# A change to a kernel

A Trainium2 kernel in Tile for eight cores. Each change is traced through the code before it is run; then its result is given, and at the end why.

## The inputs

From the reference program:

~~~python
kernel_name = 'mk_seq_preln_d1_jaxref_r8_290538'
~~~

The reference program's inputs, by name, type and shape, before any split over the cores:

~~~text
L0_attn_x: bfloat16 [4, 1024, 128]
L0_attn_wq: bfloat16 [128, 128]
L0_attn_wk: bfloat16 [128, 128]
L0_attn_wv: bfloat16 [128, 128]
L0_attn_wo: bfloat16 [128, 128]
L0_attn_bo: bfloat16 [128]
L0_ffn_router_w: bfloat16 [8, 128]
L0_ffn_w1: bfloat16 [8, 256, 128]
L0_ffn_b1: bfloat16 [8, 256]
L0_ffn_w2: bfloat16 [8, 128, 256]
L0_ffn_b2: bfloat16 [8, 128]
~~~

## The kernel

This version passes the check below.

~~~python
from concourse import mybir, bass
from concourse.replica_groups import get_cc_xor_peer_info
BF = mybir.dt.bfloat16
F32 = mybir.dt.float32
ACT = mybir.ActivationFunctionType
ALU = mybir.AluOpType
ENG = mybir.EngineType
def input_shard_spec():
    return {"L0_attn_x": (("core_a", "core_b"), None, None)}
def kernel(tc, ins, outs):
    nc = tc.nc
    out = outs[0]
    x = ins["L0_attn_x"]
    mult, add, sub, vmax, vmin = ALU.mult, ALU.add, ALU.subtract, ALU.max, ALU.min
    peh = nc.tensor.partition_id() % 2
    dvh = nc.vector.partition_id() % 2
    poh = nc.gpsimd.partition_id() % 2
    with (
        tc.sbuf_pool(name="const", bufs=1) as cp,
        tc.sbuf_pool(name="work", bufs=1) as wp,
        tc.sbuf_pool(name="gel", bufs=5) as gp,
        tc.psum_pool(name="psm", bufs=1) as pm,
    ):
        ov = out.rearrange("b s h -> (b s) h").rearrange("(r p j) h -> p r (j h)", r=8, p=128)
        every = wp.tile([128, 2, 8, 256], BF, name="every")
        ob = wp.tile([128, 2, 256], BF, name="ob")
        w1T = wp.tile([128, 16, 128], BF, name="w1T")
        w2T = wp.tile([128, 16, 128], BF, name="w2T")
        xm = wp.tile([128, 512], BF, name="xm")
        cB = wp.tile([128, 512], BF, name="cB")
        at = wp.tile([128, 512], BF, name="at")
        wT = wp.tile([128, 3, 128], BF, name="wT")
        cx = wp.tile([128, 32, 16], BF, name="cx")
        rdyn = wp.tile([128, 2], BF, name="rdyn")
        rdyn2 = wp.tile([128, 2], BF, name="rdyn2")
        order_region = tc.manual_schedule(engines={ENG.PE, ENG.DVE, ENG.Activation, ENG.Pool})
        order_region.__enter__()
        with tc.psum_pool(name="psa", bufs=1) as pa:
            xa = wp.tile([128, 8, 128], BF, name="xa")
            xv = x[0, :, :].rearrange("(g p j) h -> p g j h", g=2, j=4)
            wn = wp.tile([128, 4, 128], BF, name="wn")
            nc.sync.dma_start(out=xa[:].rearrange("p (g j) h -> p g j h", g=2), in_=xv)
            nc.scalar.dma_start(out=wn[:, 0, :], in_=ins["L0_attn_wk"][:, :])
            nc.scalar.add_instruction(mybir.InstLoadActFuncSet(
                name=nc.get_next_instruction_name(), act_func_set_id=6,
                engine=ENG.Activation, ins=[], outs=[]))
            for i, n in ((1, "wq"), (2, "wv"), (3, "wo")):
                nc.sync.dma_start(out=wn[:, i, :], in_=ins["L0_attn_" + n][:, :])
            w1n = wp.tile([128, 16, 128], BF, name="w1n")
            nc.sync.dma_start(out=w1n[:], in_=ins["L0_ffn_w1"][:, :, :].rearrange("e (q c) h -> (e q) c h", c=16))
            b1 = wp.tile([128, 16], BF, name="b1")
            nc.sync.dma_start(out=b1[:], in_=ins["L0_ffn_b1"][:, :].rearrange("e (q c) -> (e q) c", c=16))
            bo_col = wp.tile([128, 1], BF, name="bo_col")
            nc.sync.dma_start(out=bo_col[:], in_=ins["L0_attn_bo"][:].rearrange("(p o) -> p o", o=1))
            w2n = wp.tile([128, 8, 256], BF, name="w2n")
            rwn = wp.tile([128, 128], BF, name="rwn")
            nc.vector.memset(rwn[:], 0.0)
            nc.sync.dma_start(out=rwn[0:8, :], in_=ins["L0_ffn_router_w"][:, :])
            b2n = wp.tile([128, 128], BF, name="b2n")
            nc.vector.memset(b2n[:], 0.0)
            nc.sync.dma_start(out=b2n[0:8, :], in_=ins["L0_ffn_b2"][:, :])
            nc.sync.dma_start(out=w2n[:], in_=ins["L0_ffn_w2"][:, :, :].rearrange("e h f -> h e f"))
            bo_z = wp.tile([128, 128], BF, name="bo_z")
            nc.vector.memset(bo_z[:], 0.0)
            nc.sync.dma_start(out=bo_z[0:1, :], in_=ins["L0_attn_bo"][:].rearrange("(o p) -> o p", o=1))
            ones = cp.tile([128, 256], BF, name="ones")
            nc.vector.memset(ones[:], 1.0)
            mean = cp.tile([128, 1], BF, name="mean")
            nc.vector.memset(mean[:], 1.0 / 128)
            eps5 = cp.tile([128, 1], F32, name="eps5")
            nc.vector.memset(eps5[:], 1e-5)
            eps6 = cp.tile([128, 1], F32, name="eps6")
            nc.vector.memset(eps6[:], 1e-6)
            onesz = cp.tile([128, 128], BF, name="onesz")
            nc.vector.memset(onesz[:], 1.0)
            nc.vector.memset(onesz[:, 0:1], 0.0)
            ksb = wp.tile([128, 176], BF, name="ksb")
            nc.vector.memset(ksb[:], 0.0)
            e0 = cp.tile([128, 128], BF, name="e0")
            def diagm(name, off, dia, n=128, eng=None):
                t = cp.tile([n, n], BF, name=name)
                (eng or nc.gpsimd).memset(t[:], off)
                def fin():
                    nc.gpsimd.affine_select(out=t[:], in_=t[:], compare_op=ALU.not_equal, fill=dia,
                                            base=0, pattern=[[-1, n]], channel_multiplier=1)
                return t, fin
            def band(t, n, width, chan):
                nc.gpsimd.affine_select(out=t[:], in_=t[:], compare_op=ALU.is_ge, fill=0.0,
                                        base=0, pattern=[[1, n]], channel_multiplier=-chan)
                nc.gpsimd.affine_select(out=t[:], in_=t[:], compare_op=ALU.is_ge, fill=0.0,
                                        base=width - 1, pattern=[[-1, n]], channel_multiplier=chan)
            ident, f_ident = diagm("ident", 0.0, 1.0)
            f_ident()
            cen, f_cen = diagm("cen", -1.0 / 128, 127.0 / 128, eng=nc.vector)
            nident, f_nident = diagm("nident", 0.0, -1.0, eng=nc.vector)
            m16 = cp.tile([128, 16], BF, name="m16")
            nc.vector.memset(m16[:], 1.0)
            nc.vector.memset(rdyn[:, bass.ds(dvh, 1)], 0.0)
            selD = cp.tile([128, 512], BF, name="selD")
            selE = cp.tile([128, 128], BF, name="selE")
            f_cen()
            f_nident()
            nc.gpsimd.memset(rdyn2[:, bass.ds(poh, 1)], 0.0)
            nc.gpsimd.affine_select(out=m16[:], in_=m16[:], compare_op=ALU.is_ge, fill=0.0,
                                    base=0, pattern=[[-8, 16]], channel_multiplier=1)
            nc.gpsimd.affine_select(out=m16[:], in_=m16[:], compare_op=ALU.is_ge, fill=0.0,
                                    base=7, pattern=[[8, 16]], channel_multiplier=-1)
            mask = cp.tile([128, 16, 8], BF, name="mask")
            nc.gpsimd.tensor_copy(out=mask[:], in_=m16[:].unsqueeze(2).to_broadcast([128, 16, 8]))
            maskf = mask[:].rearrange("p a b -> p (a b)")
            nc.gpsimd.memset(selE[:], 1.0 / 16)
            band(selE, 128, 16, 16)
            nc.gpsimd.memset(selD[:], 1.0)
            wu = pm.tile([128, 256], F32, name="wu", tag="o1")
            def warm(n):
                for _ in range(n):
                    nc.tensor.matmul(wu[:], ones[:, 0:128], ones[:], start=True, stop=True)
            nc.tensor.matmul(wu[:, 0:128], ones[:, 0:128], ones[:, bass.ds(peh * 128, 128)], start=True, stop=True)
            warm(5)
            def nudge():
                nc.tensor.matmul(wu[:, 0:64], ones[:, 0:128], ones[:, 0:64], start=True, stop=True)
            st = wp.tile([128, 8, 6], F32, name="st")
            mv = wp.tile([128, 8, 2], F32, name="mv")
            lv = wp.tile([128, 8], F32, name="lv")
            rs = wp.tile([128, 8], F32, name="rs")
            def loc(h, j):
                return bass.ds(h * 4 + j, 1) if j < 4 else bass.ds((1 - h) * 4 + j - 4, 1)
            def stats(g):
                def ag(j):
                    nc.vector.bn_aggr(out=mv[:, j, :], in_=st[:, j, :])
                for i in range(4):
                    j = 4 * g + i
                    nc.vector.bn_stats(out=st[:, j, :], in_=xa[:, loc(dvh, j), :].rearrange("p a b -> p (a b)"))
                    if i:
                        ag(j - 1)
                ag(4 * g + 3)
            def rstd(g):
                s = slice(4 * g, 4 * g + 4)
                nc.scalar.activation(out=lv[:, s], in_=mv[:, s, 1], func=ACT.Ln, bias=eps5[:], scale=1.0)
                nc.scalar.activation(out=rs[:, s], in_=lv[:, s], func=ACT.Exp, scale=-0.5)
            xT = wp.tile([128, 2, 512], BF, name="xT")
            xTps = []
            def xtrans(g):
                t = pa.tile([128, 512], BF, name="xTp", tag=f"c{g}")
                for i in range(4):
                    nc.tensor.transpose(t[:, i * 128:(i + 1) * 128],
                                        xa[:, loc(peh, 4 * g + i), :].rearrange("p a b -> p (a b)"), ident[:])
                xTps.append(t)
            krs = []
            def kraw(g):
                kp = pa.tile([128, 4, 128], F32, name="kp", tag=f"c{2 + g}")
                for i in range(4):
                    nc.tensor.matmul(kp[:, i, :], xT[:, g, i * 128:(i + 1) * 128], wT[:, 0, :], start=True, stop=True)
                krs.append(kp)
            xs = wp.tile([128, 8, 128], BF, name="xs")
            w10 = wp.tile([128, 16], BF, name="w10")
            def xscale(g):
                h4 = poh * 4 if g == 0 else (1 - poh) * 4
                s4 = slice(4 * g, 4 * g + 4)
                nc.gpsimd.tensor_tensor(out=xs[:, s4, :], in0=xa[:, bass.ds(h4, 4), :],
                                        in1=rs[:, s4].unsqueeze(2).to_broadcast([128, 4, 128]), op=mult)
            ks = wp.tile([128, 2, 512], BF, name="ks")
            ke = wp.tile([128, 2, 512], BF, name="ke")
            kA = wp.tile([128, 8, 128], BF, name="kA")
            kB = wp.tile([128, 8, 128], BF, name="kB")
            def kscale(g):
                nc.vector.tensor_tensor(out=ks[:, g, :].rearrange("p (a b) -> p a b", a=4), in0=krs[g][:],
                                        in1=rs[:, 4 * g:4 * g + 4].unsqueeze(2).to_broadcast([128, 4, 128]), op=mult)
            def kexp(g):
                nc.scalar.activation(out=ke[:, g, :], in_=ks[:, g, :], func=ACT.Exp)
            def flat(t, g):
                return t[:, 4 * g:4 * g + 4, :].rearrange("p a b -> p (a b)")
            def krelu(g):
                nc.vector.tensor_scalar(out=flat(kB, g), in0=ks[:, g, :], scalar1=0.0, scalar2=None, op0=vmax)
            def kmin(g):
                nc.vector.tensor_scalar(out=flat(kA, g), in0=ke[:, g, :], scalar1=1.0, scalar2=None, op0=vmin)
            def gmm(g, src, first=False, last=False):
                for j in range(4 * g, 4 * g + 4):
                    f, l = first and j % 4 == 0, last and j % 4 == 3
                    nc.tensor.matmul(ksm, src[:, j, :], ones[:, 0:1], start=f, stop=l, skip_group_check=True)
                    nc.tensor.matmul(gT, xs[:, j, :], src[:, j, :], start=f, stop=l, skip_group_check=True)
            w1p = {}
            def w1trans(g, tag):
                t = pm.tile([128, 4, 128], F32, name="w1p", tag=tag)
                for i in range(4):
                    c = 4 * g + i
                    nc.tensor.matmul(t[:, i, :], w1n[:, c, :], ident[:], start=True, stop=False)
                    nc.tensor.matmul(t[:, i, :], w10[:, c:c + 1].to_broadcast([128, 128]), nident[:], start=False, stop=True)
                w1p[g] = t
            def w1evac(g):
                nc.scalar.copy(out=w1T[:, 4 * g:4 * g + 4, :], in_=w1p[g][:])
            def w2trans(g, pool, tag):
                t = pool.tile([128, 8, 128], BF, name="w2p", tag=tag)
                for i in range(8):
                    nc.tensor.transpose(t[:, i, :], w2n[:, :, 8 * g + i::16], ident[:])
                return t
            def w2evac(g, t, lo_=0, hi_=8):
                nc.vector.tensor_copy(out=w2T[:, 8 * g + lo_:8 * g + hi_, :], in_=t[:, lo_:hi_, :])
            wTp = pm.tile([128, 4, 128], BF, name="wTp", tag="o0")
            wTr = wp.tile([128, 4, 128], BF, name="wTr")
            stats(0)
            stats(1)
            nc.tensor.transpose(wTp[:, 0, :], wn[:, 0, :], ident[:])
            nc.scalar.copy(out=wTr[:, 0, :], in_=wTp[:, 0, :])
            xtrans(0)
            nudge()
            nc.scalar.copy(out=xT[:, 0, :], in_=xTps[0][:])
            wkc = pm.tile([128, 128], F32, name="wkc", tag="m0")
            nc.tensor.matmul(wkc[:], cen[:], wTr[:, 0, :], start=True, stop=True)
            nudge()
            nc.scalar.copy(out=wT[:, 0, :], in_=wkc[:])
            rstd(0)
            xscale(0)
            xtrans(1)
            nc.scalar.copy(out=xT[:, 1, :], in_=xTps[1][:])
            warm(1)
            kraw(0)
            for i in (1, 2, 3):
                nc.tensor.transpose(wTp[:, i, :], wn[:, i, :], ident[:])
            rstd(1)
            nc.scalar.copy(out=wTr[:, 1:4, :], in_=wTp[:, 1:4, :])
            nc.gpsimd.tensor_copy(out=w10[:], in_=w1n[:, :, 0])
            nc.gpsimd.tensor_tensor(out=w1n[:, :, 0], in0=b1[:], in1=w10[:], op=add)
            xscale(1)
            nc.gpsimd.memset(e0[:], 0.0)
            nc.gpsimd.memset(e0[:, 0:1], 1.0 / 128)
            band(selD, 512, 8, 8)
            hident, f_hident = diagm("hident", 0.0, 0.5)
            f_hident()
            kscale(0)
            warm(1)
            kraw(1)
            kexp(0)
            krelu(0)
            x2s = []
            for a in (0, 1):
                s = slice(a * 256, (a + 1) * 256)
                x2 = pa.tile([128, 256], F32, name="x2", tag=f"c{a}")
                nc.tensor.matmul(x2[:], cen[:], bo_col[:].to_broadcast([128, 256]), start=True, stop=False)
                nc.tensor.matmul(x2[:], cen[:], xT[:, 0, s], start=False, stop=False)
                x2s.append(x2)
            xsTp = pa.tile([128, 512], BF, name="xsTp", tag="c2")
            for j in range(4):
                nc.tensor.transpose(xsTp[:, j * 128:(j + 1) * 128], xs[:, j, :], ident[:])
            rwT = wp.tile([128, 8], BF, name="rwT")
            rwc = wp.tile([128, 2, 8], BF, name="rwc")
            rwm = wp.tile([128, 2, 8], BF, name="rwm")
            wocT = wp.tile([128, 128], BF, name="wocT")
            b2e = wp.tile([128, 128], BF, name="b2e")
            misc = pm.tile([128, 280], F32, name="misc", tag="o0")
            wqc = pm.tile([128, 2, 128], F32, name="wqc", tag="m1")
            nc.tensor.matmul(misc[:, 256:264], rwn[:], ident[:, 0:8], start=True, stop=True)
            nc.tensor.matmul(wqc[:].rearrange("p a b -> p (a b)"), cen[:],
                             wTr[:, 1:3, :].rearrange("p a b -> p (a b)"), start=True, stop=True)
            nc.scalar.copy(out=rwT[:], in_=misc[:, 256:264])
            nc.scalar.copy(out=wT[:, 1:3, :], in_=wqc[:])
            gtk = pm.tile([128, 129], F32, name="gT", tag="m0")
            gT, ksm = gtk[:, 0:128], gtk[:, 128:129]
            kscale(1)
            gmm(0, kB, first=True)
            kexp(1)
            xsT = wp.tile([128, 512], BF, name="xsT")
            nc.vector.tensor_copy(out=xsT[:], in_=xsTp[:])
            nc.tensor.matmul(misc[:, 264:272], cen[:], rwT[:], start=True, stop=True)
            w1trans(0, "o1")
            nc.scalar.copy(out=rwc[:, 0, :], in_=misc[:, 264:272])
            krelu(1)
            kmin(0)
            qps = []
            for a in (0, 1):
                qp = pa.tile([128, 256], F32, name="qp", tag=f"c{3 - a}")
                nc.tensor.matmul(qp[:], wT[:, 1, :], xsT[:, a * 256:(a + 1) * 256], start=True, stop=True)
                qps.append(qp)
            qe = wp.tile([128, 512], BF, name="qe")
            qm = wp.tile([128, 512], BF, name="qm")
            qf = wp.tile([128, 512], BF, name="qf")
            for a in (0, 1):
                s = slice(a * 256, (a + 1) * 256)
                nc.scalar.activation(out=qe[:, s], in_=qps[a][:], func=ACT.Exp)
            def qmin(a):
                s = slice(a * 256, (a + 1) * 256)
                nc.vector.tensor_scalar(out=qm[:, s], in0=qe[:, s], scalar1=1.0, scalar2=None, op0=vmin)
            def qsum(a):
                s = slice(a * 256, (a + 1) * 256)
                nc.vector.scalar_tensor_tensor(out=qf[:, s], in0=qps[a][:], scalar=0.0, in1=qm[:, s], op0=vmax, op1=add)
            gmm(1, kB)
            gmm(0, kA)
            w1evac(0)
            kmin(1)
            nc.vector.tensor_tensor(out=rwc[:, 1, :], in0=misc[:, 264:272], in1=rwc[:, 0, :], op=sub)
            gmm(1, kA, last=True)
            for i in (0, 1):
                nc.tensor.matmul(misc[:, 272:280], wn[:, 3, :], rwc[:, i, :], start=(i == 0), stop=(i == 1))
            nc.tensor.matmul(misc[:, 0:128], wn[:, 3, :], cen[:], start=True, stop=True)
            nc.tensor.matmul(misc[:, 128:256], selE[:], b2n[:], start=True, stop=True)
            nc.scalar.copy(out=wocT[:], in_=misc[:, 0:128])
            nc.scalar.copy(out=rwm[:, 0, :], in_=misc[:, 272:280])
            nc.scalar.copy(out=b2e[:], in_=misc[:, 128:256])
            w1trans(1, "o1")
            gTs = wp.tile([128, 128], BF, name="gTs")
            qmin(0)
            qsum(0)
            qmin(1)
            nc.vector.tensor_tensor(out=ksb[:, 48:64], in0=m16[:], in1=ksm.to_broadcast([128, 16]), op=mult)
            nc.vector.tensor_copy(out=gTs[:], in_=gT)
            qsum(1)
            kvp = pm.tile([128, 128], F32, name="kvp", tag="m1")
            nc.tensor.matmul(kvp[:], gTs[:], wT[:, 2, :], start=True, stop=True)
            den = pm.tile([128, 128], F32, name="den", tag="m0")
            for j in range(4):
                nc.tensor.matmul(den[:], ksb[:, 48 - 16 * j:176 - 16 * j], qf[:, j * 128:(j + 1) * 128],
                                 start=(j == 0), stop=(j == 3))
            kvb = wp.tile([128, 128], BF, name="kvb")
            nc.vector.tensor_tensor(out=kvb[:], in0=kvp[:], in1=maskf, op=mult)
            nc.vector.tensor_tensor(out=rwm[:, 1, :], in0=misc[:, 272:280], in1=rwm[:, 0, :], op=sub)
            lnd = wp.tile([128, 128], F32, name="lnd")
            rden = wp.tile([128, 128], BF, name="rden")
            nc.scalar.activation(out=lnd[:], in_=den[:], func=ACT.Ln, bias=eps6[:], scale=1.0)
            nc.scalar.activation(out=rden[:], in_=lnd[:], func=ACT.Exp, scale=-1.0)
            nums = wp.tile([128, 512], F32, name="nums")
            nps = []
            for a in (0, 1):
                num = pa.tile([128, 256], F32, name="num", tag="c2") if a == 0 else pm.tile([128, 256], F32, name="num", tag="m1")
                nc.tensor.matmul(num[:], kvb[:], qf[:, a * 256:(a + 1) * 256], start=True, stop=True)
                nps.append(num)
            w2a = w2trans(0, pm, "o0")
            nc.vector.tensor_copy(out=nums[:, 0:256], in_=nps[0][:])
            nc.scalar.copy(out=nums[:, 256:512], in_=nps[1][:])
            rdb = pa.tile([128, 512], F32, name="rdb", tag="c3")
            for j in range(4):
                nc.tensor.matmul(rdb[:, j * 128:(j + 1) * 128], selD[:, j * 128:(j + 1) * 128], rden[:], start=True, stop=True)
            w2evac(0, w2a, 0, 4)
            w1evac(1)
            w1trans(2, "m1")
            w1evac(2)
            for a in (0, 1):
                s = slice(a * 256, (a + 1) * 256)
                nc.vector.tensor_tensor(out=at[:, s], in0=rdb[:, s], in1=nums[:, s], op=mult)
            w2evac(0, w2a, 4, 8)
            sq = wp.tile([128, 512], BF, name="sq")
            hi = wp.tile([128, 512], BF, name="hi")
            lg = pm.tile([128, 4, 8], F32, name="lg", tag="m0")
            for a in (0, 1):
                s = slice(a * 256, (a + 1) * 256)
                nc.tensor.matmul(x2s[a][:], wocT[:], at[:, s], start=False, stop=True)
                nc.scalar.activation(out=sq[:, s], in_=x2s[a][:], func=ACT.Square)
                nc.vector.tensor_copy(out=hi[:, s], in_=x2s[a][:])
                nc.gpsimd.memset(hi[0:1, s], 1.0)
            for j in range(4):
                sj = slice(j * 128, (j + 1) * 128)
                for i in (0, 1):
                    nc.tensor.matmul(lg[:, j, 0:8], bo_col[:].to_broadcast([128, 128]), rwc[:, i, :], start=(i == 0), stop=False)
                    nc.tensor.matmul(lg[:, j, 0:8], xT[:, 0, sj], rwc[:, i, :], start=False, stop=False)
                    nc.tensor.matmul(lg[:, j, 0:8], at[:, sj], rwm[:, i, :], start=False, stop=(i == 1))
            ops = {}
            def opinit(qs, tag):
                n = 128 * len(qs)
                op = pm.tile([128, n], F32, name="op", tag=tag)
                nc.tensor.matmul(op[:], ident[:], xa[:, bass.ds(peh * 4 + qs[0], len(qs)), :].rearrange("p a b -> p (a b)"),
                                 start=True, stop=False, skip_group_check=True)
                nc.tensor.matmul(op[:], ones[:, 0:128], bo_z[:].unsqueeze(1).to_broadcast([128, len(qs), 128]),
                                 start=False, stop=False, skip_group_check=True)
                for i, q in enumerate(qs):
                    ops[q] = op[:, i * 128:(i + 1) * 128]
                    nc.tensor.matmul(ops[q], at[:, q * 128:(q + 1) * 128], wTr[:, 3, :], start=False, stop=False, skip_group_check=True)
                return op
            lv2 = wp.tile([128, 4], F32, name="lv2")
            r2 = wp.tile([128, 4], F32, name="r2")
            vr = pm.tile([128, 4], F32, name="vr", tag="m1")
            for j in range(4):
                nc.tensor.matmul(vr[:, j:j + 1], sq[:, j * 128:(j + 1) * 128], mean[:], start=True, stop=True)
            nc.scalar.activation(out=lv2[:], in_=vr[:], func=ACT.Ln, bias=eps5[:], scale=1.0)
            nc.scalar.activation(out=r2[:], in_=lv2[:], func=ACT.Exp, scale=-0.5)
            nc.scalar.add_instruction(mybir.InstLoadActFuncSet(
                name=nc.get_next_instruction_name(), act_func_set_id=10,
                engine=ENG.Activation, ins=[], outs=[]))
            w1trans(3, "o1")
            w2b = w2trans(1, pm, "o0")
            dg = wp.tile([128, 4, 128], BF, name="dg")
            ls = wp.tile([128, 4, 8], F32, name="ls")
            mx = wp.tile([128, 4, 8], F32, name="mx")
            ms = wp.tile([128, 4], F32, name="ms")
            gsel = wp.tile([128, 4, 8], F32, name="gsel")
            lz = wp.tile([128, 4, 8], F32, name="lz")
            th = wp.tile([128, 4, 8], F32, name="th")
            for j in range(4):
                nc.vector.max(out=mx[:, j, :], in_=lg[:, j, :])
            nc.vector.tensor_tensor(out=gsel[:], in0=lg[:], in1=mx[:, :, 1:2].to_broadcast([128, 4, 8]), op=ALU.is_ge)
            nc.vector.tensor_tensor(out=ms[:], in0=mx[:, :, 0], in1=mx[:, :, 1], op=add)
            nc.vector.tensor_scalar(out=dg[:, 0, :], in0=ident[:], scalar1=r2[:, 0:1], scalar2=None, op0=mult)
            nc.vector.tensor_scalar(out=dg[:, 1, :], in0=ident[:], scalar1=r2[:, 1:2], scalar2=None, op0=mult)
            nc.vector.scalar_tensor_tensor(out=ls[:], in0=lg[:], scalar=2.0,
                                           in1=ms[:].unsqueeze(2).to_broadcast([128, 4, 8]), op0=mult, op1=sub)
            def router_th():
                nc.vector.tensor_tensor(out=lz[:], in0=ls[:], in1=r2[:].unsqueeze(2).to_broadcast([128, 4, 8]), op=mult)
                nc.scalar.activation(out=th[:], in_=lz[:], func=ACT.Tanh, scale=0.5)
            def router_tail(a):
                s2 = slice(2 * a, 2 * a + 2)
                nc.vector.scalar_tensor_tensor(
                    out=cx[:, 16 * a:16 * a + 16, :],
                    in0=th[:, s2, :].rearrange("p a b -> p (a b)").unsqueeze(2).to_broadcast([128, 16, 16]),
                    scalar=1.0,
                    in1=gsel[:, s2, :].rearrange("p a b -> p (a b)").unsqueeze(2).to_broadcast([128, 16, 16]),
                    op0=add, op1=mult)
            def router_cb(a):
                cBp = pm.tile([128, 256], F32, name="cBp", tag="m1")
                for i in (0, 1):
                    j = 2 * a + i
                    nc.tensor.matmul(cBp[:, i * 128:(i + 1) * 128],
                                     cx[:, 8 * j:8 * j + 8, :].rearrange("p a b -> p (a b)"), hident[:],
                                     start=True, stop=True)
                return cBp
            def router_ev(a, cBp):
                nc.vector.tensor_copy(out=cB[:, a * 256:(a + 1) * 256], in_=cBp[:])
            def dgm(j):
                nc.vector.tensor_scalar(out=dg[:, j, :], in0=ident[:], scalar1=r2[:, j:j + 1], scalar2=None, op0=mult)
            def rbm(rb, js):
                n = 128 * len(js)
                nc.tensor.matmul(rb[:, 0:n], e0[:], ones[:, 0:n], start=True, stop=False, skip_group_check=True)
                for i, j in enumerate(js):
                    nc.tensor.matmul(rb[:, i * 128:(i + 1) * 128], onesz[:], dg[:, j, :], start=False,
                                     stop=(i == len(js) - 1), skip_group_check=True)
            def xmm(rb, js):
                n = 128 * len(js)
                s = slice(128 * js[0], 128 * js[0] + n)
                nc.vector.tensor_tensor(out=xm[:, s], in0=rb[:, 0:n], in1=hi[:, s], op=mult)
            rb0 = pa.tile([128, 256], F32, name="rb0", tag="c3")
            rb1 = pm.tile([128, 128], F32, name="rb1", tag="m1")
            rbm(rb0, (0,))
            rbm(rb1, (1,))
            xmm(rb0, (0,))
            xmm(rb1, (1,))
            router_th()
        with tc.psum_pool(name="psh", bufs=2, reuse_waits="tile") as ph:
            hps = {}
            def fill(i):
                qd, hh = order[i]
                hp = ph.tile([128, 8, 128], F32, name="hp", tag="hp")
                for c in range(8):
                    nc.tensor.matmul(hp[:, c, :], w1T[:, 8 * hh + c, :], xm[:, qd * 128:(qd + 1) * 128], start=True, stop=True)
                hps[i] = hp
            def opb2(qs):
                for q in qs:
                    nc.tensor.matmul(ops[q], cB[:, q * 128:(q + 1) * 128], b2e[:], start=False, stop=False, skip_group_check=True)
            ges, gss = {}, {}
            def gelu(i, p=(0, 8)):
                if p[0] == 0:
                    ges[i] = gp.tile([128, 8, 128], BF, name="ge_")
                nc.scalar.activation(out=ges[i][:, p[0]:p[1], :], in_=hps[i][:, p[0]:p[1], :], func=ACT.Gelu)
            def scale(i, p, eng):
                qd = order[i][0]
                if p[0] == 0:
                    gss[i] = gp.tile([128, 8, 128], BF, name="gs")
                n = p[1] - p[0]
                eng.tensor_tensor(out=gss[i][:, p[0]:p[1], :], in0=ges[i][:, p[0]:p[1], :],
                                  in1=cB[:, qd * 128:(qd + 1) * 128].unsqueeze(1).to_broadcast([128, n, 128]), op=mult)
            def scales(i):
                scale(i, (0, 6), nc.vector)
                scale(i, (6, 8), nc.gpsimd)
            def down(i, p=(0, 8)):
                qd, hh = order[i]
                for c in range(*p):
                    nc.tensor.matmul(ops[qd], gss[i][:, c, :], w2T[:, 8 * hh + c, :], start=False,
                                     stop=(hh == 1 and c == 7), skip_group_check=True)
            order = [(0, 0), (1, 0), (0, 1), (1, 1), (2, 0), (2, 1), (3, 0), (3, 1)]
            fill(0)
            gelu(0, (0, 4))
            gelu(0, (4, 8))
            nc.vector.tensor_copy(out=w1T[:, 12:16, :], in_=w1p[3][:])
            fill(1)
            gelu(1)
            router_tail(0)
            cBp = {}
            cBp[0] = router_cb(0)
            dgm(2)
            dgm(3)
            router_ev(0, cBp[0])
            op01 = opinit((0, 1), "o1")
            fill(2)
            gelu(2)
            scales(0)
            rb2 = pm.tile([128, 256], F32, name="rb2", tag="m1")
            rbm(rb2, (2, 3))
            xmm(rb2, (2, 3))
            down(0)
            scales(1)
            w2evac(1, w2b)
            fill(3)
            gelu(3)
            router_tail(1)
            down(1)
            opb2((0, 1))
            scales(2)
            cBp[1] = router_cb(1)
            router_ev(1, cBp[1])
            fill(4)
            gelu(4)
            down(2)
            scales(3)
            fill(5)
            gelu(5)
            opinit((2,), "o0")
            opinit((3,), "m0")
            down(3, (0, 4))
            scales(4)
            fill(6)
            gelu(6)
            down(3, (4, 8))
            nc.vector.tensor_copy(out=ob[:, 0, :], in_=op01[:])
            opb2((2, 3))
            down(4, (0, 4))
            scales(5)
            fill(7)
            gelu(7, (0, 4))
            gelu(7, (4, 8))
            down(4, (4, 8))
            down(5)
            scales(6)
            scale(7, (0, 4), nc.vector)
            nc.scalar.copy(out=ob[:, 1, 0:128], in_=ops[2])
            down(6)
            scale(7, (4, 6), nc.vector)
            scale(7, (6, 8), nc.vector)
            down(7)
            nc.vector.tensor_copy(out=ob[:, 1, 128:256], in_=ops[3])
        order_region.__exit__(None, None, None)
        with tc.collective(replica_groups=[list(range(8))], shared_outs=[every[:]], sems=4) as cc:
            for arm in tc.SwitchCoreId([ENG.Pool, ENG.SP], n=128):
                r = arm.logical % 8
                base = arm.logical - r
                def nsem(ranks):
                    return sum(bin(get_cc_xor_peer_info(base + k, k).peer_dma_mask).count("1") for k in ranks)
                if r == 0:
                    cc.wait_entry_barrier(synchronizes=[every[:]])
                    nc.sync.dma_start(out=ov[:, 0, 0:256], in_=ob[:, 0, :])
                    cc.wait_inc(cc.sems[0], nsem(range(1, 8)), acquire=[every[:, 0]])
                    nc.sync.dma_start(out=ov[:, 1:8, 0:256], in_=every[:, 0, 1:8, :])
                    nc.sync.dma_start(out=ov[:, 0, 256:512], in_=ob[:, 1, :])
                    cc.wait_inc(cc.sems[1], nsem(range(1, 8)), acquire=[every[:, 1, :, 0:128]])
                    cc.wait_inc(cc.sems[2], nsem((2, 4, 6)), acquire=[every[:, 1, 2:8:2, 128:256]])
                    nc.sync.dma_start(out=ov[:, 2:8:2, 256:512], in_=every[:, 1, 2:8:2, :])
                    cc.wait_inc(cc.sems[3], nsem((1, 3, 5, 7)), acquire=[every[:, 1, 1:8:2, 128:256]])
                    nc.sync.dma_start(out=ov[:, 1:8:2, 256:512], in_=every[:, 1, 1:8:2, :])
                else:
                    info = get_cc_xor_peer_info(arm.logical, r)
                    for sem, a, lo_, hi_ in ((0, 0, 0, 256), (1, 1, 0, 128), (2 + r % 2, 1, 128, 256)):
                        cc.remote_dma(every[:, a, r, lo_:hi_], ob[:, a, lo_:hi_], remote_sem=cc.sems[sem], pid=info.peer_pid,
                                      routing_id=info.peer_routing_id, dma_engine_mask=info.peer_dma_mask)
~~~

## The check

Each version is built for the chip and then run in the instruction-level simulator with its race detector on. The run must end, and the outputs must be finite and agree with the reference within bounds. A version can fail by a data race, a semaphore race, a deadlock, NaN or inf, wrong values, a read of memory that it has not written, or a refusal by the build. The simulator fills memory that was never written with NaN and refuses most reads of bytes that still belong to an earlier tile. Tile gives a tile its slot at its first write; tiles of one tag take their slots in the order in which the code first writes them, while other ready work may be reordered; a deadlock over slots is found when the kernel is built.

## Change 1, to the kernel above

~~~diff
--- before.py
+++ after.py
@@ -36,10 +36,11 @@
         order_region = tc.manual_schedule(engines={ENG.PE, ENG.DVE, ENG.Activation, ENG.Pool})
         order_region.__enter__()
         with tc.psum_pool(name="psa", bufs=1) as pa:
-            xa = wp.tile([128, 8, 128], BF, name="xa")
+            xq = [wp.tile([128, 4, 128], BF, name=f"xq{k}") for k in (0, 1)]
             xv = x[0, :, :].rearrange("(g p j) h -> p g j h", g=2, j=4)
             wn = wp.tile([128, 4, 128], BF, name="wn")
-            nc.sync.dma_start(out=xa[:].rearrange("p (g j) h -> p g j h", g=2), in_=xv)
+            for k in (0, 1):
+                nc.sync.dma_start(out=xq[k][:].rearrange("p (g j) h -> p g j h", g=2), in_=xv[:, :, 2 * k:2 * k + 2, :])
             nc.scalar.dma_start(out=wn[:, 0, :], in_=ins["L0_attn_wk"][:, :])
             nc.scalar.add_instruction(mybir.InstLoadActFuncSet(
                 name=nc.get_next_instruction_name(), act_func_set_id=6,
@@ -116,21 +117,22 @@
                 for _ in range(n):
                     nc.tensor.matmul(wu[:], ones[:, 0:128], ones[:], start=True, stop=True)
             nc.tensor.matmul(wu[:, 0:128], ones[:, 0:128], ones[:, bass.ds(peh * 128, 128)], start=True, stop=True)
-            warm(5)
+            warm(2)
             def nudge():
                 nc.tensor.matmul(wu[:, 0:64], ones[:, 0:128], ones[:, 0:64], start=True, stop=True)
             st = wp.tile([128, 8, 6], F32, name="st")
             mv = wp.tile([128, 8, 2], F32, name="mv")
             lv = wp.tile([128, 8], F32, name="lv")
             rs = wp.tile([128, 8], F32, name="rs")
-            def loc(h, j):
-                return bass.ds(h * 4 + j, 1) if j < 4 else bass.ds((1 - h) * 4 + j - 4, 1)
+            def loc(h, t):
+                g = h if t < 4 else 1 - h
+                return xq[(t % 4) // 2][:, bass.ds(g * 2 + t % 2, 1), :].rearrange("p a b -> p (a b)")
             def stats(g):
                 def ag(j):
                     nc.vector.bn_aggr(out=mv[:, j, :], in_=st[:, j, :])
                 for i in range(4):
                     j = 4 * g + i
-                    nc.vector.bn_stats(out=st[:, j, :], in_=xa[:, loc(dvh, j), :].rearrange("p a b -> p (a b)"))
+                    nc.vector.bn_stats(out=st[:, j, :], in_=loc(dvh, j))
                     if i:
                         ag(j - 1)
                 ag(4 * g + 3)
@@ -140,12 +142,11 @@
                 nc.scalar.activation(out=rs[:, s], in_=lv[:, s], func=ACT.Exp, scale=-0.5)
             xT = wp.tile([128, 2, 512], BF, name="xT")
             xTps = []
-            def xtrans(g):
-                t = pa.tile([128, 512], BF, name="xTp", tag=f"c{g}")
-                for i in range(4):
-                    nc.tensor.transpose(t[:, i * 128:(i + 1) * 128],
-                                        xa[:, loc(peh, 4 * g + i), :].rearrange("p a b -> p (a b)"), ident[:])
-                xTps.append(t)
+            def xtrans(g, tiles):
+                if len(xTps) == g:
+                    xTps.append(pa.tile([128, 512], BF, name="xTp", tag=f"c{g}"))
+                for i in tiles:
+                    nc.tensor.transpose(xTps[g][:, i * 128:(i + 1) * 128], loc(peh, 4 * g + i), ident[:])
             krs = []
             def kraw(g):
                 kp = pa.tile([128, 4, 128], F32, name="kp", tag=f"c{2 + g}")
@@ -155,10 +156,11 @@
             xs = wp.tile([128, 8, 128], BF, name="xs")
             w10 = wp.tile([128, 16], BF, name="w10")
             def xscale(g):
-                h4 = poh * 4 if g == 0 else (1 - poh) * 4
-                s4 = slice(4 * g, 4 * g + 4)
-                nc.gpsimd.tensor_tensor(out=xs[:, s4, :], in0=xa[:, bass.ds(h4, 4), :],
-                                        in1=rs[:, s4].unsqueeze(2).to_broadcast([128, 4, 128]), op=mult)
+                h2 = poh * 2 if g == 0 else (1 - poh) * 2
+                for k in (0, 1):
+                    s2 = slice(4 * g + 2 * k, 4 * g + 2 * k + 2)
+                    nc.gpsimd.tensor_tensor(out=xs[:, s2, :], in0=xq[k][:, bass.ds(h2, 2), :],
+                                            in1=rs[:, s2].unsqueeze(2).to_broadcast([128, 2, 128]), op=mult)
             ks = wp.tile([128, 2, 512], BF, name="ks")
             ke = wp.tile([128, 2, 512], BF, name="ke")
             kA = wp.tile([128, 8, 128], BF, name="kA")
@@ -180,13 +182,14 @@
                     nc.tensor.matmul(ksm, src[:, j, :], ones[:, 0:1], start=f, stop=l, skip_group_check=True)
                     nc.tensor.matmul(gT, xs[:, j, :], src[:, j, :], start=f, stop=l, skip_group_check=True)
             w1p = {}
-            def w1trans(g, tag):
-                t = pm.tile([128, 4, 128], F32, name="w1p", tag=tag)
-                for i in range(4):
+            def w1trans(g, tag, tiles=range(4)):
+                if g not in w1p:
+                    w1p[g] = pm.tile([128, 4, 128], F32, name="w1p", tag=tag)
+                t = w1p[g]
+                for i in tiles:
                     c = 4 * g + i
                     nc.tensor.matmul(t[:, i, :], w1n[:, c, :], ident[:], start=True, stop=False)
                     nc.tensor.matmul(t[:, i, :], w10[:, c:c + 1].to_broadcast([128, 128]), nident[:], start=False, stop=True)
-                w1p[g] = t
             def w1evac(g):
                 nc.scalar.copy(out=w1T[:, 4 * g:4 * g + 4, :], in_=w1p[g][:])
             def w2trans(g, pool, tag):
@@ -200,20 +203,21 @@
             wTr = wp.tile([128, 4, 128], BF, name="wTr")
             stats(0)
             stats(1)
+            xtrans(0, (0, 1))
+            warm(1)
             nc.tensor.transpose(wTp[:, 0, :], wn[:, 0, :], ident[:])
             nc.scalar.copy(out=wTr[:, 0, :], in_=wTp[:, 0, :])
-            xtrans(0)
-            nudge()
+            xtrans(0, (2, 3))
+            warm(1)
             nc.scalar.copy(out=xT[:, 0, :], in_=xTps[0][:])
             wkc = pm.tile([128, 128], F32, name="wkc", tag="m0")
             nc.tensor.matmul(wkc[:], cen[:], wTr[:, 0, :], start=True, stop=True)
-            nudge()
             nc.scalar.copy(out=wT[:, 0, :], in_=wkc[:])
             rstd(0)
             xscale(0)
-            xtrans(1)
+            xtrans(1, range(4))
             nc.scalar.copy(out=xT[:, 1, :], in_=xTps[1][:])
-            warm(1)
+            nudge()
             kraw(0)
             for i in (1, 2, 3):
                 nc.tensor.transpose(wTp[:, i, :], wn[:, i, :], ident[:])
@@ -262,7 +266,7 @@
             xsT = wp.tile([128, 512], BF, name="xsT")
             nc.vector.tensor_copy(out=xsT[:], in_=xsTp[:])
             nc.tensor.matmul(misc[:, 264:272], cen[:], rwT[:], start=True, stop=True)
-            w1trans(0, "o1")
+            w1trans(0, "o1", range(3))
             nc.scalar.copy(out=rwc[:, 0, :], in_=misc[:, 264:272])
             krelu(1)
             kmin(0)
@@ -285,7 +289,6 @@
                 nc.vector.scalar_tensor_tensor(out=qf[:, s], in0=qps[a][:], scalar=0.0, in1=qm[:, s], op0=vmax, op1=add)
             gmm(1, kB)
             gmm(0, kA)
-            w1evac(0)
             kmin(1)
             nc.vector.tensor_tensor(out=rwc[:, 1, :], in0=misc[:, 264:272], in1=rwc[:, 0, :], op=sub)
             gmm(1, kA, last=True)
@@ -296,7 +299,8 @@
             nc.scalar.copy(out=wocT[:], in_=misc[:, 0:128])
             nc.scalar.copy(out=rwm[:, 0, :], in_=misc[:, 272:280])
             nc.scalar.copy(out=b2e[:], in_=misc[:, 128:256])
-            w1trans(1, "o1")
+            w1trans(0, "o1", (3,))
+            w1evac(0)
             gTs = wp.tile([128, 128], BF, name="gTs")
             qmin(0)
             qsum(0)
@@ -323,16 +327,15 @@
                 num = pa.tile([128, 256], F32, name="num", tag="c2") if a == 0 else pm.tile([128, 256], F32, name="num", tag="m1")
                 nc.tensor.matmul(num[:], kvb[:], qf[:, a * 256:(a + 1) * 256], start=True, stop=True)
                 nps.append(num)
-            w2a = w2trans(0, pm, "o0")
+            w1trans(1, "o0")
             nc.vector.tensor_copy(out=nums[:, 0:256], in_=nps[0][:])
             nc.scalar.copy(out=nums[:, 256:512], in_=nps[1][:])
             rdb = pa.tile([128, 512], F32, name="rdb", tag="c3")
             for j in range(4):
                 nc.tensor.matmul(rdb[:, j * 128:(j + 1) * 128], selD[:, j * 128:(j + 1) * 128], rden[:], start=True, stop=True)
+            w1evac(1)
+            w2a = w2trans(0, pm, "o1")
             w2evac(0, w2a, 0, 4)
-            w1evac(1)
-            w1trans(2, "m1")
-            w1evac(2)
             for a in (0, 1):
                 s = slice(a * 256, (a + 1) * 256)
                 nc.vector.tensor_tensor(out=at[:, s], in0=rdb[:, s], in1=nums[:, s], op=mult)
@@ -356,7 +359,7 @@
             def opinit(qs, tag):
                 n = 128 * len(qs)
                 op = pm.tile([128, n], F32, name="op", tag=tag)
-                nc.tensor.matmul(op[:], ident[:], xa[:, bass.ds(peh * 4 + qs[0], len(qs)), :].rearrange("p a b -> p (a b)"),
+                nc.tensor.matmul(op[:], ident[:], xq[qs[0] // 2][:, bass.ds(peh * 2 + qs[0] % 2, len(qs)), :].rearrange("p a b -> p (a b)"),
                                  start=True, stop=False, skip_group_check=True)
                 nc.tensor.matmul(op[:], ones[:, 0:128], bo_z[:].unsqueeze(1).to_broadcast([128, len(qs), 128]),
                                  start=False, stop=False, skip_group_check=True)
@@ -364,9 +367,11 @@
                     ops[q] = op[:, i * 128:(i + 1) * 128]
                     nc.tensor.matmul(ops[q], at[:, q * 128:(q + 1) * 128], wTr[:, 3, :], start=False, stop=False, skip_group_check=True)
                 return op
+            w1trans(2, "m1")
+            w1evac(2)
             lv2 = wp.tile([128, 4], F32, name="lv2")
             r2 = wp.tile([128, 4], F32, name="r2")
-            vr = pm.tile([128, 4], F32, name="vr", tag="m1")
+            vr = pa.tile([128, 4], F32, name="vr", tag="c2")
             for j in range(4):
                 nc.tensor.matmul(vr[:, j:j + 1], sq[:, j * 128:(j + 1) * 128], mean[:], start=True, stop=True)
             nc.scalar.activation(out=lv2[:], in_=vr[:], func=ACT.Ln, bias=eps5[:], scale=1.0)
@@ -374,8 +379,7 @@
             nc.scalar.add_instruction(mybir.InstLoadActFuncSet(
                 name=nc.get_next_instruction_name(), act_func_set_id=10,
                 engine=ENG.Activation, ins=[], outs=[]))
-            w1trans(3, "o1")
-            w2b = w2trans(1, pm, "o0")
+            w1trans(3, "o0")
             dg = wp.tile([128, 4, 128], BF, name="dg")
             ls = wp.tile([128, 4, 8], F32, name="ls")
             mx = wp.tile([128, 4, 8], F32, name="mx")
@@ -385,12 +389,6 @@
             th = wp.tile([128, 4, 8], F32, name="th")
             for j in range(4):
                 nc.vector.max(out=mx[:, j, :], in_=lg[:, j, :])
-            nc.vector.tensor_tensor(out=gsel[:], in0=lg[:], in1=mx[:, :, 1:2].to_broadcast([128, 4, 8]), op=ALU.is_ge)
-            nc.vector.tensor_tensor(out=ms[:], in0=mx[:, :, 0], in1=mx[:, :, 1], op=add)
-            nc.vector.tensor_scalar(out=dg[:, 0, :], in0=ident[:], scalar1=r2[:, 0:1], scalar2=None, op0=mult)
-            nc.vector.tensor_scalar(out=dg[:, 1, :], in0=ident[:], scalar1=r2[:, 1:2], scalar2=None, op0=mult)
-            nc.vector.scalar_tensor_tensor(out=ls[:], in0=lg[:], scalar=2.0,
-                                           in1=ms[:].unsqueeze(2).to_broadcast([128, 4, 8]), op0=mult, op1=sub)
             def router_th():
                 nc.vector.tensor_tensor(out=lz[:], in0=ls[:], in1=r2[:].unsqueeze(2).to_broadcast([128, 4, 8]), op=mult)
                 nc.scalar.activation(out=th[:], in_=lz[:], func=ACT.Tanh, scale=0.5)
@@ -414,9 +412,9 @@
                 nc.vector.tensor_copy(out=cB[:, a * 256:(a + 1) * 256], in_=cBp[:])
             def dgm(j):
                 nc.vector.tensor_scalar(out=dg[:, j, :], in0=ident[:], scalar1=r2[:, j:j + 1], scalar2=None, op0=mult)
+            def rbe(rb, n):
+                nc.tensor.matmul(rb[:, 0:n], e0[:], ones[:, 0:n], start=True, stop=False, skip_group_check=True)
             def rbm(rb, js):
-                n = 128 * len(js)
-                nc.tensor.matmul(rb[:, 0:n], e0[:], ones[:, 0:n], start=True, stop=False, skip_group_check=True)
                 for i, j in enumerate(js):
                     nc.tensor.matmul(rb[:, i * 128:(i + 1) * 128], onesz[:], dg[:, j, :], start=False,
                                      stop=(i == len(js) - 1), skip_group_check=True)
@@ -426,19 +424,28 @@
                 nc.vector.tensor_tensor(out=xm[:, s], in0=rb[:, 0:n], in1=hi[:, s], op=mult)
             rb0 = pa.tile([128, 256], F32, name="rb0", tag="c3")
             rb1 = pm.tile([128, 128], F32, name="rb1", tag="m1")
+            rbe(rb0, 128)
+            rbe(rb1, 128)
+            dgm(0)
             rbm(rb0, (0,))
+            dgm(1)
             rbm(rb1, (1,))
+            nc.vector.tensor_tensor(out=gsel[:], in0=lg[:], in1=mx[:, :, 1:2].to_broadcast([128, 4, 8]), op=ALU.is_ge)
             xmm(rb0, (0,))
             xmm(rb1, (1,))
+            nc.vector.tensor_tensor(out=ms[:], in0=mx[:, :, 0], in1=mx[:, :, 1], op=add)
+            nc.vector.scalar_tensor_tensor(out=ls[:], in0=lg[:], scalar=2.0,
+                                           in1=ms[:].unsqueeze(2).to_broadcast([128, 4, 8]), op0=mult, op1=sub)
             router_th()
+            w2b = w2trans(1, pm, "o1")
         with tc.psum_pool(name="psh", bufs=2, reuse_waits="tile") as ph:
             hps = {}
-            def fill(i):
+            def fill(i, p=(0, 8)):
                 qd, hh = order[i]
-                hp = ph.tile([128, 8, 128], F32, name="hp", tag="hp")
-                for c in range(8):
-                    nc.tensor.matmul(hp[:, c, :], w1T[:, 8 * hh + c, :], xm[:, qd * 128:(qd + 1) * 128], start=True, stop=True)
-                hps[i] = hp
+                if p[0] == 0:
+                    hps[i] = ph.tile([128, 8, 128], F32, name="hp", tag="hp")
+                for c in range(*p):
+                    nc.tensor.matmul(hps[i][:, c, :], w1T[:, 8 * hh + c, :], xm[:, qd * 128:(qd + 1) * 128], start=True, stop=True)
             def opb2(qs):
                 for q in qs:
                     nc.tensor.matmul(ops[q], cB[:, q * 128:(q + 1) * 128], b2e[:], start=False, stop=False, skip_group_check=True)
@@ -463,8 +470,9 @@
                     nc.tensor.matmul(ops[qd], gss[i][:, c, :], w2T[:, 8 * hh + c, :], start=False,
                                      stop=(hh == 1 and c == 7), skip_group_check=True)
             order = [(0, 0), (1, 0), (0, 1), (1, 1), (2, 0), (2, 1), (3, 0), (3, 1)]
-            fill(0)
+            fill(0, (0, 4))
             gelu(0, (0, 4))
+            fill(0, (4, 8))
             gelu(0, (4, 8))
             nc.vector.tensor_copy(out=w1T[:, 12:16, :], in_=w1p[3][:])
             fill(1)
@@ -475,19 +483,20 @@
             dgm(2)
             dgm(3)
             router_ev(0, cBp[0])
-            op01 = opinit((0, 1), "o1")
+            op01 = opinit((0, 1), "o0")
             fill(2)
             gelu(2)
             scales(0)
             rb2 = pm.tile([128, 256], F32, name="rb2", tag="m1")
+            rbe(rb2, 256)
             rbm(rb2, (2, 3))
             xmm(rb2, (2, 3))
             down(0)
             scales(1)
+            router_tail(1)
             w2evac(1, w2b)
             fill(3)
             gelu(3)
-            router_tail(1)
             down(1)
             opb2((0, 1))
             scales(2)
@@ -499,7 +508,7 @@
             scales(3)
             fill(5)
             gelu(5)
-            opinit((2,), "o0")
+            opinit((2,), "o1")
             opinit((3,), "m0")
             down(3, (0, 4))
             scales(4)
@@ -510,8 +519,9 @@
             opb2((2, 3))
             down(4, (0, 4))
             scales(5)
-            fill(7)
+            fill(7, (0, 4))
             gelu(7, (0, 4))
+            fill(7, (4, 8))
             gelu(7, (4, 8))
             down(4, (4, 8))
             down(5)
@@ -522,9 +532,9 @@
             scale(7, (4, 6), nc.vector)
             scale(7, (6, 8), nc.vector)
             down(7)
-            nc.vector.tensor_copy(out=ob[:, 1, 128:256], in_=ops[3])
+            nc.scalar.copy(out=ob[:, 1, 128:256], in_=ops[3])
         order_region.__exit__(None, None, None)
-        with tc.collective(replica_groups=[list(range(8))], shared_outs=[every[:]], sems=4) as cc:
+        with tc.collective(replica_groups=[list(range(8))], shared_outs=[every[:]], sems=5) as cc:
             for arm in tc.SwitchCoreId([ENG.Pool, ENG.SP], n=128):
                 r = arm.logical % 8
                 base = arm.logical - r
@@ -537,12 +547,11 @@
                     nc.sync.dma_start(out=ov[:, 1:8, 0:256], in_=every[:, 0, 1:8, :])
                     nc.sync.dma_start(out=ov[:, 0, 256:512], in_=ob[:, 1, :])
                     cc.wait_inc(cc.sems[1], nsem(range(1, 8)), acquire=[every[:, 1, :, 0:128]])
-                    cc.wait_inc(cc.sems[2], nsem((2, 4, 6)), acquire=[every[:, 1, 2:8:2, 128:256]])
-                    nc.sync.dma_start(out=ov[:, 2:8:2, 256:512], in_=every[:, 1, 2:8:2, :])
-                    cc.wait_inc(cc.sems[3], nsem((1, 3, 5, 7)), acquire=[every[:, 1, 1:8:2, 128:256]])
-                    nc.sync.dma_start(out=ov[:, 1:8:2, 256:512], in_=every[:, 1, 1:8:2, :])
+                    for k, (r0, r1) in enumerate(((1, 3), (3, 6), (6, 8))):
+                        cc.wait_inc(cc.sems[2 + k], nsem(range(r0, r1)), acquire=[every[:, 1, r0:r1, 128:256]])
+                        nc.sync.dma_start(out=ov[:, r0:r1, 256:512], in_=every[:, 1, r0:r1, :])
                 else:
                     info = get_cc_xor_peer_info(arm.logical, r)
-                    for sem, a, lo_, hi_ in ((0, 0, 0, 256), (1, 1, 0, 128), (2 + r % 2, 1, 128, 256)):
+                    for sem, a, lo_, hi_ in ((0, 0, 0, 256), (1, 1, 0, 128), (2 + r // 3, 1, 128, 256)):
                         cc.remote_dma(every[:, a, r, lo_:hi_], ob[:, a, lo_:hi_], remote_sem=cc.sems[sem], pid=info.peer_pid,
                                       routing_id=info.peer_routing_id, dma_engine_mask=info.peer_dma_mask)
~~~

### Trace

1. Hunks in order:
 - `xa` becomes `xq[0]` and `xq[1]`, each [128, 4, 128], with two loads on sync.
 - `warm(5)` becomes `warm(2)`; `loc`, `stats`, `xtrans` and `xscale` are re-indexed.
 - `w1trans` takes `tiles` and keeps its tile in `w1p`.
 - `xtrans(0)` is split, and warm/nudge calls move (bank `o1`).
 - `w1trans(0)` is split 3+1, with `w1evac(0)` later.
 - Tags move: w1p[1] to `o0`, w2a to `o1`, w1p[3] to `o0`, w2b to `o1`, vr to `c2`, op01 to `o0`, op2 to `o1`. w1p[2] keeps `m1` but is written later.
 - `rbe` is split from `rbm`; the router vector ops and `dgm(0)`, `dgm(1)` are reordered.
 - `fill` is split in halves for 0 and 7; `router_tail(1)` moves earlier; the last `ob` copy goes to ScalarE.
 - The collective has 5 semaphores, with groups (1,3), (3,6), (6,8).

2. Input split. Does every old index reach the same row? Old `xa` position is g*4+j. New position is tile j//2, index g*2 + j%2, filled from `xv[:, :, 2 * k:2 * k + 2, :]`. For h=1, t=0: old 4, which is g=1, j=0; new `xq[0]` index 2. For h=1, t=6: old (0)*4+2 = 2; new g=0, tile (6%4)//2 = 1, index 0, which is g=0, j=2. For h=0, t=7: old 7; new `xq[1]` index 3, g=1, j=3. All agree, and the largest index is 3 of 4. Both tiles are fully written before any read. The names differ, as those in `diagm` do under bufs=1, so the two do not share a slot.

3. `xscale`. For g=1, k=1: `s2` is 6:8, and the source is `xq[1][:, ds((1-poh)*2, 2)]`, the other half's j=2,3; `rs` columns 6:8 hold the same tiles' statistics, since `stats` writes column j from `loc(dvh, j)`. Shapes are [128, 2, 128] on both sides, all SBUF, legal on GpSimd. In `opinit`, q=(0,1) gives `xq[0]` at peh*2 length 2; q=2 gives `xq[1]` at peh*2; q=3 gives peh*2+1. These match peh*4+q.

4. `xtrans` split. `xTps[0]` is created at the first call and written in columns 0:256, then 256:512; `xT[:, 0, :]` is copied only after both. The PE work between goes to `wTp` (`o0`) and `wu` (`o1`), different banks. Nothing stale is read.

5. Tag `o1`: wu, w1p[0], w2a, w2b, op2. The last wu write is `warm(1)` before `kraw(1)`, ahead of `w1trans(0, "o1", range(3))`. Can the late fourth tile harm the first three? Its `start=True` clears written-bits of the bank but no data, as the Trainium skill's PSUM page states, and the first three groups are already finished. `w1evac(0)` follows all four. w2a's first write waits for that copy; on ScalarE it stands after the `b2e` copy, whose matmul PE issues before the fourth tile. No circle. w2b waits for `w2evac(0, w2a, 4, 8)`, earlier on VectorE. op2 waits for `w2evac(1, w2b)`, before `fill(3)` in the code.

6. Tag `o0`: wTp, misc, w1p[1], w1p[3], op01. Misc's last reader is `rwm[:, 1, :]` on VectorE, and the `b2e`, `wocT` and `rwm[:, 0, :]` copies precede it in code; `w1trans(1, "o0")` comes after all. `w1evac(1)` on ScalarE follows the `nums` copy, which needs only num[1], already issued. w1p[3] waits for `w1evac(1)`. Its reader is the vector copy to `w1T[:, 12:16]`, placed before `opinit((0, 1), "o0")`. That copy needs only earlier PE work, so PE reaches op01 without waiting on itself.

7. Tags `m1`, `c2`, `c3`, `m0`. `m1`: wqc, kvp, num[1], w1p[2], rb1, cBp, rb2, cBp. num[1] is copied to `nums` before w1p[2]; `w1evac(2)` precedes `rbe(rb1, 128)`; on ScalarE it sits after the squares and before `lv2`, and its PE source sits before the vr matmuls. Then `xmm(rb1)` frees it for cBp, and `router_ev(0)` frees it for rb2. `c2`: kp, xsTp, qp, num[0], vr; num[0] is read on VectorE before. `c3` rb0 follows rdb, read by the `at` products. `m0` lg is last read by `ls`, before `opinit((3,), "m0")`. Every release lies earlier in its engine's order.

8. `rbe`/`rbm`. Does something clear the bits between them? rb0 is in `c3` and rb1 in `m1`; between `rbe` and its `rbm` only these two banks are written, so the sums hold. `dgm(0)` and `dgm(1)` write `dg` before the matmuls that read it; `r2` is from ScalarE earlier. VectorE order is dgm 0, dgm 1, gsel, xmm 0, xmm 1, ms, ls, lz: `ls` uses `ms`, lz uses `ls`, and `gsel` is read only by `router_tail`. `gsel` and `ls` have one PSUM input each. rb2 keeps `rbe(rb2, 256)`; no call lost its start.

9. `fill` in halves. hp is 8*128*4 = 4096 bytes, two banks: c 0–3 and 4–7. `gelu(0, (0, 4))` reads the first while PE writes the second, so no bank is shared. For order[0], hh=0 reads w1T 0:8, from `w1evac(0)` and `w1evac(1)`. fill(2) is the first with hh=1, needing 8:16: `w1evac(2)` and the vector copy precede it. Fill 7 reuses fill 5's slot after `gelu(5)`. psh takes the banks of c0–c3, whose last readers (squares, `hi`, `lv2`, `xmm(rb0)`) are all issued earlier.

10. `w2evac(1, w2b)` still precedes `down(2)`, the first user of w2T 8:16. `router_tail(1)` writes cx 16:32 while `router_cb(0)` reads 0:16. The Tanh follows the load of set 10, and the Ln/Exp uses stay ahead of it. The ScalarE copy of ops[3] follows `down(7)` and reads bank `m0`; ops[2] was in `o1`.

11. Collective. Sender semaphore 2 + r//3: r=1,2 to 2; r=3,4,5 to 3; r=6,7 to 4. Receiver waits count `nsem(range(1, 3))`, (3,6), (6,8) on sems 2, 3, 4: the same sets. The highest index, 4, is below 5. Each store reads columns 0:128, acquired under sems[1], and 128:256, acquired just before. Rows 1..7 are each stored once.

12. The riskiest new access is the permuted reuse of `o0` and `o1` by w1p, w2a, w2b and the ops accumulators; the in-order evacuations of steps 5 and 6 close it. The forecast is that the check is passed.

Verdict before the run: it passes the check (chance of passing: 90 in 100).

### Result

The version passed the check.

## Why change 1 passed

A near version read memory that it had not written, or went out of bounds:

~~~text
concourse.bass_interp.WorkerFailure: Worker process crashed during simulation: 1 (exit code 1), 2 (exit code 1), 3 (exit code 1), 4 (exit code 1), 5 (exit code 1), 6 (exit code 1), 7 (exit code 1), 8 (exit code 1)
Worker 1 raised RuntimeError: Attempt to read data for psum tensor rb2_588 (id: 36) accessed memory that's potentially conflicting with
- cBp_563 (line 404, id: 33)
(The other workers' errors are in this exception's `raised`, and on stderr.)
~~~

From that version to this one:

~~~diff
--- before.py
+++ after.py
@@ -489,4 +489,5 @@
             scales(0)
             rb2 = pm.tile([128, 256], F32, name="rb2", tag="m1")
+            rbe(rb2, 256)
             rbm(rb2, (2, 3))
             xmm(rb2, (2, 3))
~~~

The change takes the opening matmul out of `rbm`: `rbe` now issues `nc.tensor.matmul(rb[:, 0:n], e0[:], ones[:, 0:n], start=True, ...)`, and `rbm` holds only `start=False` matmuls. All three users must therefore call `rbe` first; `rb0` and `rb1` do, and for `rb2` the line is `rbe(rb2, 256)`.

The near version lacks exactly that line. There the first instruction on `rb2` is an accumulating matmul, which, as the Trainium skill's PSUM page states, adds wherever the written-bit is set. `rb2` shares tag `m1` with `cBp`, whose two `router_cb(0)` matmuls wrote all 256 columns with `start=True`. The second of them cleared the whole bank's bits and set those of columns 128:256. Nothing cleared these afterwards, so an add there would take in `cBp`'s bytes. The message says this: a read for `rb2` touched memory "potentially conflicting with" `cBp`. It names the two tensors, not the reading instruction; by those bits the second `rbm` matmul, on columns 128:256, is the likely one.

In the passing version the `rbe` matmul clears the bank's bits and overwrites columns 0:256, so both later matmuls add to `rb2`'s own data. Before the change the same matmul stood inside `rbm`.

The retagged `o0` and `o1` tiles hold for a similar reason: each new tile opens with a starting matmul or a transpose, after its predecessor's last reader.

On a chip. No chip run of this version is shown, and a pass in the simulator leaves that open.

The trace in hindsight. Step 8 decided it: it asks whether `rbe` and `rbm` stay paired and records that "rb2 keeps `rbe(rb2, 256)`; no call lost its start". The near run shows that very line to be needed. Step 12 ranks the tag permutation as riskier, and the tag order in steps 5 to 7 recounts correctly. The pass settles the slot order of `o0`, `o1`, `m1` and `c2`, and the regrouped semaphores: senders 1,2 then 3,4,5 then 6,7 match ranges (1,3), (3,6), (6,8) on slots 2, 3, 4.

To carry over. When a PSUM helper's starting matmul is split into its own function, check that every caller of the accumulating half calls the starting half first on the same tile, above all where the slot last held another tag-mate.
